# A change to a kernel

A Trainium2 kernel in raw Bass. Each change is traced through the code before it is run; then its result is given, and at the end why.

## The inputs

From the reference program:

~~~python
kernel_name = 'mk_seq_preln_d2_jaxref_r8_9b7748'
~~~

The reference program's inputs, by name, type and shape:

~~~text
L0_attn_x: float32 [1, 1024, 256]
L0_attn_Wq: float32 [256, 2048]
L0_attn_Wk: float32 [256, 2048]
L0_attn_Wv: float32 [256, 2048]
L0_attn_Wo: float32 [2048, 256]
L0_attn_betas: float32 [1, 16, 1, 128]
L0_ffn_gate_w: float32 [16, 256]
L0_ffn_w_gate_up: float32 [16, 256, 352]
L0_ffn_w_down: float32 [16, 176, 256]
L0_ffn_shared_gate_up: float32 [256, 704]
L0_ffn_shared_down: float32 [352, 256]
L1_attn_W_Q: float32 [256, 256]
L1_attn_W_K: float32 [256, 256]
L1_attn_W_V: float32 [256, 256]
L1_ffn_router_w: float32 [8, 256]
L1_ffn_gate_w: float32 [8, 176, 256]
L1_ffn_up_w: float32 [8, 176, 256]
L1_ffn_down_w: float32 [8, 256, 176]
~~~

## The kernel

This version passes the check below. Parts that the changes do not touch are left out, as marked.

~~~python
from contextlib import ExitStack
import concourse.bass as bass
from concourse import mybir
F32 = mybir.dt.float32
F32R = mybir.dt.float32r
BF16 = mybir.dt.bfloat16
I32 = mybir.dt.int32
ALU = mybir.AluOpType
ACT = mybir.ActivationFunctionType
AX = mybir.AxisListType
P = 128
T = 1024
D = 256
NT = T // P
KD = D // P
HALF = T // 2
TPH = NT // 2
EPS = 1e-5
H, DK, SEG = 16, 128, 64
NSEG = T // SEG
HQ = 4
NQ = H // HQ
GROUP = 2
MC = DK + 1
SCORE_SCALE = float(1.0 / DK ** 0.5)
GAMMA, SCALE_BASE = 0.96875, 64
# ... lines 27 to 34 left out
def table_columns(experts, picks):
    at, begin = {}, 0
    for name, n in (("upper", P), ("lane", P), ("full", NT), ("earlier", experts * experts),
                    ("block", blocks_of(experts, picks)), ("row", 1), ("tile", picks * NT),
                    ("spare", blocks_of(experts, picks)), ("rank", experts), ("one", 1), ("first", 1)):
        at[name] = begin, begin + n
        begin += n
    return at
def fr(ap):
    return ap.bitcast(F32)
class Norm:
# ... lines 46 to 63 left out
    def invert(self, pool, n, half):
        tiles = slice(half * TPH, (half + 1) * TPH)
# ... lines 66 to 68 left out
    def statistics(self, dve, n, half, loaded=None):
# ... lines 70 to 78 left out
        at = slice(half * TPH, (half + 1) * TPH)
        dve.tensor_scalar(self.var_eps[:, at], self.mean_var[:, at, 1], EPS, None, ALU.add)\
# ... lines 81 to 94 left out
    def high(self, act, n, half, banks):
        for k in range(KD):
            b = KD * half + k
            act.wait_ge(self.xT_done, 4 * n + b + 1)
            act.activation(self.xh[:, k, half * HALF:(half + 1) * HALF], banks[b][:, :], ACT.Copy)\
# ... lines 100 to 122 left out
class SharedTiles:
    def __init__(self, weights):
        self.weights = weights
        self.rows = [min(P, SHARED - j * P) for j in range(-(-SHARED // P))]
    def load(self, sp, stage, j, loaded):
        w, rows = self.weights, self.rows[j]
        gate = w["shared_gate_up"][:, j * P:j * P + rows]
        up = w["shared_gate_up"][:, SHARED + j * P:SHARED + j * P + rows]
        down = w["shared_down"][j * P:j * P + rows, :]
        for i, src in ((0, gate), (1, up)):
            dst = stage[:, i, :].rearrange("p (k n) -> p k n", k=KD)[:, :, 0:rows]
            sp.dma_start(dst, src.rearrange("(k p) n -> p k n", p=P)).then_inc(loaded, 16)
        sp.dma_start(stage[0:rows, 2, :], down).then_inc(loaded, 16)
# ... lines 136 to 143 left out
def delta_attention(nc, outer, norm, carried, x, ident, ident_ready, scratch, x_in, Wq, Wk, Wv, Wo, betas, mask_in,
                    place_in, next_tiles, signals):
    with ExitStack() as ctx:
# ... lines 147 to 154 left out
        L = [bank(f"local{i}") for i in range(2)]
# ... lines 156 to 158 left out
        w_high = [sb(f"w_high{i}", [P, KD, HQ * DK], F32R) for i in range(2)]
        w_low = [sb(f"w_low{i}", [P, KD, HQ * DK], F32R) for i in range(2)]
# ... lines 161 to 164 left out
        mask = sb("mask", [P, SEG])
        beta_t, beta_e = sb("beta_t", [P, H]), sb("beta_e", [P, H])
        beta, one_less_beta = sb("beta", [P, H]), sb("one_less_beta", [P, H])
        beta_q, one_less_q = sb("beta_q", [P, HQ]), sb("one_less_q", [P, HQ])
        start = sb("memory_start", [P, GROUP * MC])
        qT, kT = carried.space, sb("kT", [P, HQ, T])
        sqk = sb("sigma", [P, HQ, NT, 4, SEG])
        sk = [sb(f"sigma_k{i}", [P, HALF]) for i in range(2)]
        skt = sb("sigma_k_tokens", [P, HQ, NT, DK])
        v = sb("v", [P, NT, HQ * DK])
        read = sb("memory_reading", [P, 2, HQ, TPH, DK])
        att = sb("attT", [P, 2, HQ, HALF])
        mz = [sb(f"memory_copy{g}", [P, GROUP, MC]) for g in range(2)]
        nr = [sb(f"denominators{g}", [P, GROUP]) for g in range(2)]
        dl = [[sb(f"minus_delta{g}{par}", [P, GROUP, MC]) for par in range(2)] for g in range(2)]
        sm = sb("scores", [P, NT, SEG])
# ... lines 181 to 186 left out
        pTs = [x_space[:, (2 + i) * HALF:(3 + i) * HALF] for i in range(2)]
# ... lines 188 to 206 left out
        pT_ready, pTs_ready, bt_ready, bt_copied = (
# ... lines 208 to 213 left out
        norm.xn[0] = att[:, 0, :, :].rearrange("p h t -> p (h t)").rearrange("p (t d) -> p t d", d=D)
        norm_banks = [*A, *L]
        STAGES, STEPS = 2 * NQ, NSEG // 2
        early = SEG - SEG // NQ
# ... lines 218 to 233 left out
        def w_cols(w, turn):
            return w[:, bass.ts(turn, HQ * DK)].rearrange("(k p) n -> p k n", p=P)
        with nc.Block() as block:
            @block.sync
            def _(sp):
                x_tiles = x_in.rearrange("a (t p) n -> p (a t) n", p=P)
                for t in range(0, NT, 2):
                    sp.dma_start(x[:, t:t + 2, :], x_tiles[:, t:t + 2, :]).then_inc(x_loaded[t // 2], 16)
                sp.dma_start(w_staged[:, :, :], w_cols(Wq, 0)).then_inc(w_loaded, 16)
                sp.dma_start(mask[:, :], mask_in).then_inc(mask_loaded, 16)
                sp.dma_start(beta_t[:, :], betas).then_inc(beta_loaded, 16)
                def load_weights(w, turn, splits):
                    sp.wait_ge(low_done, splits)
                    sp.dma_start(w_staged[:, :, :], w_cols(w, turn)).then_inc(w_loaded, 16)
                def store_out(it, half, n):
                    tokens = scratch.rearrange("(b s q h m) d -> b s q h m d", b=2, s=STEPS, h=HQ, m=4)
                    sp.wait_ge(y_copied, n + 1)
                    for h in range(HQ):
                        sp.dma_start(tokens[half, :, bass.ds(it, 1), h, :, :],
                                     y_out[32 * h:32 * h + 32, :]).then_inc(y_stored, 16)
                for i, w in enumerate((Wk, Wv)):
                    sp.dma_start(at_start[i][:, :, :], w_cols(w, 0)).then_inc(start_loaded[i], 16)
                sp.dma_start(wo[:, :, :], Wo.rearrange("(i p) n -> p i n", p=P)).then_inc(wo_loaded, 16)
                load_weights(Wq, 0, 1)
                load_weights(Wk, 0, 4)
                def turn(it, first, last):
                    load_weights(Wv, it, 6 * it + 5)
                    if not first:
                        store_out(it - 1, 0, 2 * it - 2)
                    if not last:
                        load_weights(Wq, it + 1, 6 * it + 6)
                        load_weights(Wk, it + 1, 6 * it + 7)
                        load_weights(Wv, it + 1, 6 * it + 8)
                    if not first:
                        store_out(it - 1, 1, 2 * it - 1)
                    if not last:
                        load_weights(Wq, it + 1, 6 * it + 9)
                        load_weights(Wk, it + 1, 6 * it + 10)
                all_turns(sp, turn)
                sp.wait_ge(sigma_ready, 8 * STAGES)
                sp.dma_start(x[:, 0:TPH, :], x_tiles[:, 0:TPH, :]).then_inc(x_reloaded[0], 16)
                sp.wait_ge(sc_ready, 2 * STAGES)
                sp.dma_start(place[:, :, :], place_in).then_inc(place_loaded, 16)
                sp.wait_ge(y_stored, 64 * (STAGES - 2))
                of_segment = scratch.rearrange("(b t par r) d -> b par r t d", b=2, t=TPH, par=2)
                for par in range(2):
                    sp.dma_start(y_in[1][par * SEG:par * SEG + early, :, :], of_segment[1, par, 0:early, :, :])\
                      .then_inc(y_loaded[1], 16)
                next_tiles.load_first(sp, carried)
                sp.wait_ge(bt_ready, 4 * STAGES)
                sp.dma_start(x[:, TPH:NT, :], x_tiles[:, TPH:NT, :]).then_inc(x_reloaded[1], 16)
                store_out(NQ - 1, 0, STAGES - 2)
                sp.wait_ge(y_stored, 64 * (STAGES - 1))
                sp.dma_start(y_in[0], scratch.rearrange("(t p) d -> p t d", p=P)[:, 0:TPH, :]).then_inc(y_loaded[0], 16)
            @block.gpsimd
            def _(pool):
                pool.memset(ones[:, :], 1.0).then_inc(consts_set, 1)
                pool.memset(start[:, :], 0.0).then_inc(consts_set, 1)
                pool.wait_ge(consts_set, 2)
                pool.memset(start[:, :].rearrange("p (g c) -> p g c", g=GROUP)[:, :, DK:MC], -1.0 / DK)\
                    .then_inc(consts_set, 1)
                norm.set_power(pool)
                for half in range(2):
                    norm.invert(pool, 0, half)
                one = ones[:, 0:1].unsqueeze(2).to_broadcast([P, KD, DK])
                heads = [slice(h * DK, (h + 1) * DK) for h in range(HQ)]
                def split(i, n, start=None):
                    if start is not None:
                        pool.wait_ge(start_loaded[start], 16)
                        w_stage = at_start[start]
                    else:
                        pool.wait_ge(w_loaded, 16 * n - 32)
                        w_stage = w_staged
                    for of in heads:
                        last = pool.tensor_tensor(w_high[i][:, :, of], w_stage[:, :, of], one, ALU.mult)
                    last.then_inc(high_done, 1)
                    pool.wait_ge(high_done, n)
                    for of in heads:
                        last = pool.tensor_tensor(w_low[i][:, :, of], w_stage[:, :, of], fr(w_high[i][:, :, of]),
                                                  ALU.subtract)
                    last.then_inc(low_done, 1)
                def set_constants():
                    for g in range(2):
                        for par in range(2):
                            rows = slice(par * SEG, (par + 1) * SEG)
                            pool.wait_ge(consts_set, 3 + 2 * (2 * g + par))
                            pool.memset(dl[g][par][:, :, :], 0.0).then_inc(consts_set, 1)
                            pool.wait_ge(consts_set, 4 + 2 * (2 * g + par))
                            pool.memset(dl[g][par][rows, :, DK:MC], -1.0).then_inc(consts_set, 1)
                    pool.wait_ge(consts_set, 11)
                    pool.memset(probs[:, :, :], 0.0).then_inc(consts_set, 1)
                def shift_scores(n):
                    pool.wait_ge(max_ready, n + 1)
                    pool.tensor_tensor(sm[:, :, :], sm[:, :, :], mx[:, :].unsqueeze(2).to_broadcast([P, NT, SEG]),
                                       ALU.subtract).then_inc(shifted, 1)
                def probabilities(n, before=True):
                    pool.wait_ge(inv_ready, n + 1)
                    if before:
                        pool.wait_ge(pT_ready, 2 * n)
                    for par in range(2):
                        rows = slice(par * SEG, (par + 1) * SEG)
                        pool.tensor_tensor(probs[rows, :, par * SEG:(par + 1) * SEG], sm[rows, :, :],
                                           rs[rows, :].unsqueeze(2).to_broadcast([SEG, NT, SEG]), ALU.mult)\
# ... lines 337 to 367 left out
                with pool.Fori(0, STAGES - 3) as i:
                    stage(i + 1)
                stage(STAGES - 2, False, True, False)
                stage(STAGES - 1, False, False, False)
                norm.invert(pool, 1, 0)
            @block.tensor
            def _(pe):
# ... lines 375 to 384 left out
                def project(n, half, u, free=None, at_start=None):
# ... lines 386 to 398 left out
                    for k in range(KD):
                        if u < 8:
                            i, h = u // 4, u % 4
                            cols = slice(half * HALF, (half + 1) * HALF)
                            last = split3(pe, b[:, :],
                                          (w_high[i][:, k, h * DK:(h + 1) * DK], w_low[i][:, k, h * DK:(h + 1) * DK]),
                                          (xh[:, k, cols], xl[:, k, cols]), k == 0, k == KD - 1)
                        else:
                            j = half * TPH + u - 8
                            last = split3(pe, b[:, :], (xh[:, k, j * P:(j + 1) * P], xl[:, k, j * P:(j + 1) * P]),
                                          (w_high[0][:, k, :], w_low[0][:, k, :]), k == 0, k == KD - 1)
                    last.then_inc(proj_ready, 1)
                def turn_sigma_k(n, half, h, at_start=None):
                    b = A[SIGMA_K_BANK[h]] if at_start is None else at_start
                    if at_start is not None:
                        pass
                    elif h < 2:
                        pe.wait_ge(qk_copied, 8 * n + h + 7)
                    else:
                        pe.wait_ge(skt_copied, 4 * n + h)
                    pe.wait_ge(sigma_ready, 8 * n + h + 5)
                    for t in range(TPH):
                        last = pe.transpose(b[:, t * P:(t + 1) * P], sk[h % 2][:, t * P:(t + 1) * P], ident[:, :])
                    last.then_inc(skt_ready, 1)
                def seed(g):
                    pe.matmul(MM[g][:, 0:GROUP * MC], ident[:, :], start[:, :], start=True, stop=True,
                              skip_group_check=True).then_inc(upd_ready[g], 1)
                def read_memory(it, g, s):
                    pair, par = s // 2, s % 2
                    pe.wait_ge(mem_copied[g], 16 * it + s + 1)
                    for hh in range(GROUP):
                        last = pe.matmul(KQ[g][:, hh * MC:(hh + 1) * MC],
                                         sqk[:, GROUP * g + hh, pair, 2 * par:2 * par + 2, :], mz[g][:, hh, :],
                                         start=True, stop=True)
                    last.then_inc(kq_ready[g], 1)
                def update_memory(it, g, s):
                    pair, par = s // 2, s % 2
                    pe.wait_ge(dl_ready[g], 15 * it + s + 1)
                    for hh in range(GROUP):
                        last = pe.matmul(MM[g][:, hh * MC:(hh + 1) * MC], skt[:, GROUP * g + hh, pair, :],
                                         dl[g][par][:, hh, :], start=False, stop=True, skip_group_check=True)
                    last.then_inc(upd_ready[g], 1)
                def scores(n, half, pp):
                    for s in range(STEPS):
                        for hh in range(GROUP):
                            h, pair, par = GROUP * pp + hh, s // 2, s % 2
                            seg = slice((half * STEPS + s) * SEG, (half * STEPS + s + 1) * SEG)
                            at = (hh * TPH + pair) * SEG
                            last = pe.matmul(L[0][par * SEG:(par + 1) * SEG, at:at + SEG], qT[:, h, seg], kT[:, h, seg],
                                             start=True, stop=True)
                    last.then_inc(sc_ready, 1)
                def turn_probs(n, pp, hh):
# ... lines 451 to 462 stand in the diff
                        last = pe.transpose(L[READINGS_BANK[h]][:, t * P:(t + 1) * P], read[:, half, h, t, :], ident[:, :])
                    last.then_inc(at_ready, 1)
                def project_out(half, part):
                    rows = att[:, half, :, :].rearrange("p h t -> p (h t)")
                    for i in part:
                        last = pe.matmul(A[1][:, 0:D], rows[:, i::H], wo[:, i, :], start=(i == 0), stop=(i == H - 1))
                        if i == H - 1:
                            last.then_inc(wo_ready, 1)
                def slot(it, half, m, first, last):
                    n = 2 * it + half
                    ahead, behind = not (last and half), not (first and not half)
                    if m == 0:
                        if behind:
                            pe.wait_ge(bt_copied, 4 * n - 1)
                        scores(n, half, 0)
                    if m == 6:
                        if behind:
                            pe.wait_ge(att_ready, 4 * n - 1)
                        pe.wait_ge(masked, 2 * n + 1)
                        scores(n, half, 1)
                    if behind and m in READINGS_AT:
                        h = READINGS_AT[m]
                        if h == 0:
                            pe.wait_ge(bt_copied, 4 * n)
                            for g in range(2):
                                pe.wait_ge(read_ready[g], STEPS * n)
                        elif h == 2:
                            pe.wait_ge(masked, 2 * n + 1)
                        else:
                            pe.wait_ge(att_ready, 4 * n - 4 + (h + 1) // 2)
                        turn_reading(1 - half, h)
                    if m == 8:
                        pe.wait_ge(p_ready, 4 * n + 2)
                        pe.wait_ge(masked, 2 * n + 2)
                        turn_probs(n, 0, 0)
                        if behind:
                            pe.wait_ge(att_ready, 4 * n)
                        turn_probs(n, 0, 1)
                    if m == 12:
                        pe.wait_ge(p_ready, 4 * n + 4)
                        for hh in range(2):
# ... lines 504 to 511 stand in the diff
                                turn_sigma_k(n + 1, 1 - half, u)
                                continue
                            free = None
                            if u == 0:
                                free = v_copied, 4 * n + 4
                            elif u == 1:
                                free = (skt_copied, 4 * n + 4) if first else (y_copied, n - 1)
                            project(n + 1, 1 - half, u, free)
                    out_at = OUT_AT if ahead else LAST_OUT_AT
                    if behind and m in out_at:
                        if m == min(out_at):
                            pe.wait_ge(att_ready, 4 * n)
                            if ahead:
                                pe.wait_ge(skt_copied, 4 * n + 8)
                            else:
                                pe.wait_ge(y_copied, n - 1)
                        project_out(1 - half, out_at[m])
                def turn(it, first, last):
                    for half in range(2):
                        n = 2 * it + half
                        pe.wait_ge(sigma_ready, 8 * n + 8)
                        pe.wait_ge(skt_copied, 4 * n + 4)
                        for at in range(STEPS):
                            s = half * STEPS + at
                            read_memory(it, 0, s)
                            if s:
                                update_memory(it, 1, s - 1)
                            else:
                                seed(1)
                            slot(it, half, 2 * at, first, last)
                            read_memory(it, 1, s)
                            if s < NSEG - 1:
                                update_memory(it, 0, s)
                            elif not last:
                                seed(0)
                            slot(it, half, 2 * at + 1, first, last)
                norm.wait_split(pe, 0, 0)
                for i, (what, u) in enumerate(AT_START):
                    if i == 2:
                        norm.wait_split(pe, 0, 1)
                    if i >= 4:
                        wait_copied(*AT_START[i - 4])
                    if what == "turn":
                        turn_sigma_k(0, 0, u, norm_banks[i % 4])
                    else:
# ... lines 557 to 562 left out
                n = STAGES
                for h in range(HQ):
                    if h == 0:
                        pe.wait_ge(bt_copied, 4 * n)
# ... lines 567 to 575 left out
                pe.wait_ge(y_copied, STAGES)
                for t in range(TPH):
                    last = pe.matmul(L[t // 2][:, t % 2 * D:(t % 2 + 1) * D], place[:, t, :], y_out[:, :],
                                     start=True, stop=True)
                    if t % 2:
                        last.then_inc(placed, 1)
            @block.scalar
            def _(act):
                act.wait_ge(w_loaded, 16)
                act.activation(w_high[0][:, :, :], w_staged[:, :, :], ACT.Copy).then_inc(high_done, 1)
                for half in range(2):
                    norm.high(act, 0, half, norm_banks)
                act.wait_ge(beta_loaded, 16)
                act.activation(beta_e[:, :], beta_t[:, :], ACT.Exp, scale=-1.0).then_inc(beta_exp, 1)
                def copy_projection(n, half, u, at_start=None):
                    bank = A[PROJECT_BANK[u]] if at_start is None else at_start
                    act.wait_ge(proj_ready, 12 * n + u + 1)
                    if u < 8:
                        if u >= 2:
                            act.wait_ge(sigma_ready, 8 * n + u - 1)
                        act.activation(e[u % 2][:, :], bank[:, :], ACT.Exp)
                        act.activation((qT, kT)[u // 4][:, u % 4, half * HALF:(half + 1) * HALF], bank[:, :],
                                       ACT.Copy).then_inc(qk_copied, 1)
                    else:
                        act.activation(v[:, half * TPH + u - 8, :], bank[:, :], ACT.Copy).then_inc(v_copied, 1)
                def copy_sigma_k(n, half, h, at_start=None):
                    bank = A[SIGMA_K_BANK[h]] if at_start is None else at_start
                    act.wait_ge(skt_ready, 4 * n + h + 1)
                    act.activation(skt[:, h, half * TPH:(half + 1) * TPH, :],
                                   bank[:, :].rearrange("p (t c) -> p t c", t=TPH), ACT.Copy)\
                       .then_inc(skt_copied, 1)
                def copy_memory(it, g, n):
                    act.wait_ge(upd_ready[g], 16 * it + n + 1)
                    act.activation(mz[g][:, :, :], MM[g][:, 0:GROUP * MC].rearrange("p (h c) -> p h c", h=GROUP),
                                   ACT.Copy).then_inc(mem_copied[g], 1)
                def scale_reading(it, g, s):
                    half, pair, par = s // STEPS, s % STEPS // 2, s % 2
                    rows = slice(SEG, P) if par == 0 else slice(0, SEG)
                    act.wait_ge(nr_ready[g], 16 * it + s + 1)
                    for hh in range(GROUP):
                        last = act.activation(read[rows, half, GROUP * g + hh, pair, :],
                                              KQ[g][rows, hh * MC:hh * MC + DK], ACT.Copy, scale=nr[g][rows, hh:hh + 1])
                    last.then_inc(read_ready[g], 1)
                def exp_scores(n, pp):
                    act.wait_ge(shifted, 2 * n + pp + 1)
                    act.activation(sm[:, :, :], sm[:, :, :], ACT.Exp).then_inc(exp_ready, 1)
                def copy_probs(n, pp):
                    for hh in range(2):
# ... lines 624 to 634 stand in the diff
                    act.wait_ge(wo_ready, n + 1)
                    act.activation(y_out[:, :], A[1][:, 0:D], ACT.Copy).then_inc(y_copied, 1)
                def copy_ahead(it, half, m, last):
                    n = 2 * it + half
                    if not (last and half):
                        for what, u in AHEAD_AT.get(m - 1, ()):
                            (copy_sigma_k if what == "turn" else copy_projection)(n + 1, 1 - half, u)
                def slot(it, half, m, first, last):
                    n = 2 * it + half
                    if m == 0 and not first:
                        copy_out(n - 2, None)
                    if m in (4, 9):
                        exp_scores(n, m // 8)
                    if m in (9, 13):
                        copy_probs(n, (m - 9) // 4)
                    if m in (11, 15):
                        if m == 11 and not half:
                            act.wait_ge(beta_q_set, it + 1)
                        scale_local(n, half, (m - 11) // 4)
                def turn(it, first, last):
                    for half in range(2):
                        for at in range(STEPS):
                            s = half * STEPS + at
                            copy_ahead(it, half, 2 * at, last)
                            copy_memory(it, 1, s)
                            scale_reading(it, 0, s)
                            slot(it, half, 2 * at, first, last)
                            copy_ahead(it, half, 2 * at + 1, last)
                            if s < NSEG - 1:
                                copy_memory(it, 0, s + 1)
                            elif not last:
                                copy_memory(it, 0, NSEG)
                            scale_reading(it, 1, s)
                            slot(it, half, 2 * at + 1, first, last)
                for i, (what, u) in enumerate(AT_START):
                    (copy_sigma_k if what == "turn" else copy_projection)(0, 0, u, norm_banks[i % 4])
                copy_memory(0, 0, 0)
                all_turns(act, turn)
                copy_out(STAGES - 2)
                copy_out(STAGES - 1)
            @block.vector
            def _(dve):
                for half in range(2):
                    norm.statistics(dve, 0, half, x_loaded)
                for half in range(2):
# ... lines 680 to 691 left out
                def by_segment(t, par):
                    return t.rearrange("p (a b c) -> p a b c", b=2, c=SEG)[:, :, par, :]
                def sigma(n, half, u):
# ... lines 695 to 705 left out
                    for par in range(2):
                        block_at = 1 + par if i == 0 else 3 * par
                        out = sqk[:, h, half * TPH:(half + 1) * TPH, block_at, :]
                        if i:
                            last = dve.tensor_copy(out, by_segment(sk[h % 2][:, :], par))
                        else:
                            last = dve.scalar_tensor_tensor(out=out, in0=by_segment(natural, par), scalar=0.0,
                                                            in1=by_segment(e[u % 2][:, :], par), op0=ALU.max, op1=ALU.add)
                    last.then_inc(sigma_ready, 1)
                def step(it, g, s):
                    pair, par = s // 2, s % 2
                    rows = slice(par * SEG, (par + 1) * SEG)
                    dve.wait_ge(kq_ready[g], 16 * it + s + 1)
                    both = KQ[g][:, 0:GROUP * MC].rearrange("p (h c) -> p h c", h=GROUP)
                    dve.reciprocal(nr[g][:, :], both[:, :, DK]).then_inc(nr_ready[g], 1)
# ... lines 721 to 723 left out
                    for hh in range(GROUP):
                        h = GROUP * g + hh
                        last = dve.scalar_tensor_tensor(
                            out=dl[g][par][rows, hh, 0:DK], in0=KQ[g][rows, hh * MC:hh * MC + DK],
                            scalar=nr[g][rows, hh:hh + 1], in1=v[rows, pair, h * DK:(h + 1) * DK],
                            op0=ALU.mult, op1=ALU.subtract)
                    last.then_inc(dl_ready[g], 1)
                def mask_scores(n, before):
# ... lines 732 to 734 left out
                    dve.scalar_tensor_tensor(
                        out=sm[:, :, :], in0=L[0][:, :].rearrange("p (a c) -> p a c", a=NT), scalar=SCORE_SCALE,
                        in1=mask[:, :].unsqueeze(1).to_broadcast([P, NT, SEG]), op0=ALU.mult, op1=ALU.add)\
# ... lines 738 to 745 left out
                def add_reading(n, half, h):
                    dve.wait_ge(at_ready, 4 * n + h + 1)
                    src = L[READINGS_BANK[h]][:, :].rearrange("p (a b c) -> p a b c", b=2, c=SEG)
                    dst = att[:, half, h, :].rearrange("p (a b c) -> p a b c", b=2, c=SEG)
                    for par in range(2):
                        last = dve.scalar_tensor_tensor(
                            out=dst[:, :, par, :], in0=src[:, :, 1 - par, :], scalar=beta_q[:, h:h + 1],
                            in1=dst[:, :, par, :], op0=ALU.mult, op1=ALU.add)
                    last.then_inc(att_ready, 1)
                def set_beta(it):
                    dve.tensor_scalar(beta_q[:, :], beta[:, bass.ts(it, HQ)], 1.0, None, ALU.mult)
                    dve.tensor_scalar(one_less_q[:, :], one_less_beta[:, bass.ts(it, HQ)], 1.0, None, ALU.mult)\
# ... lines 758 to 773 left out
                def turn(it, first, last):
                    for half in range(2):
                        dve.wait_ge(v_copied, 8 * it + 4 * half + 4)
                        for at in range(STEPS):
                            for g in range(2):
                                step(it, g, half * STEPS + at)
                                slot(it, half, 2 * at + g, first, last)
# ... lines 781 to 787 left out
                for h in range(HQ):
                    add_reading(STAGES - 1, 1, h)
# ... lines 790 to 796 left out
                for par in range(2):
                    rows = slice(par * SEG, par * SEG + early)
                    dve.tensor_tensor(x[rows, TPH:NT, :], x[rows, TPH:NT, :], y_in[1][rows, :, :], ALU.add)\
# ... lines 800 to 802 left out
                for b in range(2):
                    dve.wait_ge(placed, b + 1)
                    at = slice(TPH + 2 * b, TPH + 2 * b + 2)
                    dve.tensor_tensor(x[:, at, :], x[:, at, :], L[b][:, :].rearrange("p (t d) -> p t d", d=D), ALU.add)
def sparse_layer(nc, outer, norm, carried, x, ident, ident_ready, tag, experts, picks, w, tiles=None, next_w=None,
                 out=None, signals=()):
    with ExitStack() as ctx:
# ... lines 810 to 815 left out
        E, K, KT = experts, picks, picks * NT
        NB = blocks_of(E, K)
        shared = tiles is not None
        units = 2 * len(tiles.rows) if shared else 0
        N = 1 if shared else 3
        BEHIND = 4 if out is None else 0
        RING, ROW = (4, D) if out is None else (8, 2 * D)
# ... lines 823 to 826 left out
        SLOTS = slice(COUNTS + (NT + 1) * E, COUNTS + (NT + 1) * E + 2 * NB)
        xh, xl = norm.xh, norm.xl
        rows = nc.dram_tensor(f"rows_{tag}", (T, ROW), F32).ap()
# ... lines 830 to 835 left out
        at = table_columns(E, K)
        def const(name):
            lo, hi = at[name]
# ... lines 839 to 859 left out
        before, begin = sb("before", [P, E, E]), sb("begin", [P, E])
# ... lines 861 to 916 left out
        with nc.Block() as block:
            @block.sync
            def _(sp):
# ... lines 920 to 922 left out
                if out is not None:
                    for half in range(2):
                        sp.dma_start(rows[half * HALF:(half + 1) * HALF, D:2 * D].rearrange("(t p) d -> p t d", p=P),
# ... lines 926 to 945 left out
            def _(pool):
                if shared:
# ... lines 948 to 955 left out
                    last = tiles.rows[2]
# ... lines 957 to 985 left out
                def gather(b):
                    pool.indirect_dma_start(
                        out=xs[b % RING][:, :], out_offset=None, in_=rows[:, :],
# ... lines 989 to 1016 left out
            def _(pe):
                pe.wait_ge(ident_ready, 2)
                norm.turn(pe, N, 0, acc)
                def logits(half):
                    if half == 0:
                        pe.wait_ge(router_split if shared else router_loaded, 1 if shared else 16)
                    if shared:
                        norm.wait_split(pe, N, half)
                    else:
                        pe.wait_ge(turned_done, KD * half + KD)
                    for t in range(half * TPH, (half + 1) * TPH):
                        tok = slice(t * P, (t + 1) * P)
                        if shared:
                            to = R[:, 2 * t * E:2 * (t + 1) * E]
                        else:
                            to = R[:, t * E:(t + 1) * E]
                        for k in range(KD):
                            if shared:
                                pe.matmul(to, xh[:, k, tok], router_split3[:, k, :, :].rearrange("p a e -> p (a e)"),
                                          start=k == 0, stop=False, skip_group_check=True)
                                last = pe.matmul(to[:, 0:E], xl[:, k, tok], router_split3[:, k, 0, :],
                                                 start=False, stop=k == KD - 1, skip_group_check=True)
                            else:
                                last = pe.matmul(to, turned[:, k, tok], router[:, k, :], start=k == 0, stop=k == KD - 1)
                    last.then_inc(l_ready, 1)
                def project(n, i):
                    q, half = n // 2, n % 2
                    count, cols = tiles.rows[q], slice(half * HALF, (half + 1) * HALF)
# ... lines 1045 to 1050 left out
                    for k in range(KD):
                        of = slice(k * P, k * P + count)
# ... lines 1053 to 1058 left out
                def down(n):
                    q, half = n // 2, n % 2
                    count = tiles.rows[q]
                    pe.wait_ge(hl_done, n + 1)
                    d = (w_high[q][0:count, 2, :], w_low[q][0:count, 2, :])
                    for t in range(TPH):
                        tok = slice(t * P, (t + 1) * P)
# ... lines 1066 to 1103 left out
                        last = pe.transpose(XT[b % 2][:, k * P:(k + 1) * P], xs[b % RING][:, k * P:(k + 1) * P],
                                            ident[:, :])
                    last.then_inc(xt_ready, 1)
                def block_gate_up(b, first):
                    pe.wait_ge(xt_copied, b + 1)
                    if b >= 2:
                        pe.wait_ge(block_gated, b - 1)
                    for k in range(KD):
                        last = pe.matmul(GU[b % 2][:, 0:2 * INTER], xT[b % 2][:, k, :],
                                         flat[:, bass.ds(first + k * 2 * INTER, 2 * INTER)],
                                         start=k == 0, stop=k == KD - 1)
                    last.then_inc(gu_ready, 1)
                def turn_hidden(b):
                    pe.wait_ge(block_gated, b + 1)
                    if b >= 2:
                        pe.wait_ge(ht_copied, b - 1)
                    for k in range(KD):
                        last = pe.transpose(HT[b % 2][:, k * P:(k + 1) * P], h[b % 2][:, k * P:(k + 1) * P], ident[:, :])
                    last.then_inc(ht_ready, 1)
                def block_down(b, first):
                    pe.wait_ge(ht_copied, b + 1)
                    if b >= 2:
                        pe.wait_ge(y_copied, b - 1)
                    for k, count in enumerate((P, INTER - P)):
                        last = pe.matmul(Y[b % 2][:, 0:D], hT[b % 2][0:count, k, :],
                                         flat[0:count, bass.ds(first + 4 * INTER + k * D, D)],
                                         start=k == 0, stop=k == 1)
                    last.then_inc(y_ready, 1)
                if shared:
                    norm.wait_split(pe, N, 0)
                    project(0, 0)
                    norm.turn(pe, N, 1, acc)
                    project(0, 1)
                    logits(0)
                    logits(1)
                    gate_up(1)
                    down(0)
                    count_tokens()
                    gate_up(2)
                    down(1)
                    gate_up(3)
                    down(2)
                    gate_up(4)
                    number_slots()
                    down(3)
                    gate_up(5)
# ... lines 1150 to 1157 stand in the diff
                def find_weights(b):
                    return pe.value_load(weight_at[b:b + 1, 0:1], min_val=0, max_val=(E - 1) * WIDE)
                if out is not None:
                    number_shares()
                turn_rows(0)
                turn_rows(1)
                if shared:
                    down(5)
                pe.wait_ge(experts_ready, 1)
                firsts = {b: find_weights(b) for b in range(2)}
                pe.wait_ge(weights_loaded, 16 * E)
                for b in range(NB + 2):
                    if b < NB:
                        block_gate_up(b, firsts[b])
                    if b + 2 < NB:
                        firsts[b + 2] = find_weights(b + 2)
                        turn_rows(b + 2)
                    if shared and b == 1:
                        pe.wait_ge(added, 4)
                    if 0 <= b - 1 < NB:
                        turn_hidden(b - 1)
                    if b >= 2:
                        block_down(b - 2, firsts[b - 2])
            @block.scalar
            def _(act):
                def store_rows(half):
                    act.wait_ge(norm.xn_done, NT * N + (half + 1) * TPH)
                    act.dma_start(rows[half * HALF:(half + 1) * HALF, 0:D].rearrange("(t p) d -> p t d", p=P),
                                  norm.xn[N][:, half * TPH:(half + 1) * TPH, :]).then_inc(rows_stored, 16)
                def silu(n):
                    half, count = n % 2, tiles.rows[n // 2]
                    act.wait_ge(g_ready, n + 1)
                    act.activation(sg[half][0:count, :], G[0:count, :], ACT.Silu).then_inc(silu_done, 1)
                def high(n):
                    half, count = n % 2, tiles.rows[n // 2]
                    act.wait_ge(h1_done, n + 1)
                    if n >= 2:
                        act.wait_ge(down_done, n - 1)
                    act.activation(h_high[half][0:count, :], ht[half][0:count, :], ACT.Copy).then_inc(hh_done, 1)
                def copy_turned(half):
                    for k in range(KD):
                        b = KD * half + k
                        act.wait_ge(norm.xT_done, 4 * N + b + 1)
                        act.activation(turned[:, k, half * HALF:(half + 1) * HALF], acc[b][:, :], ACT.Copy)\
                           .then_inc(turned_done, 1)
                if shared:
                    act.wait_ge(carried.tile_loaded[0], 48)
                    act.activation(w_high[0][:, :, :], stage[0][:, :, :], ACT.Copy).then_inc(high_done, 1)
# ... lines 1206 to 1221 left out
                def copy_rows(b):
# ... lines 1223 to 1225 left out
                    act.activation(xT[b % 2][:, :, :], XT[b % 2][:, 0:D].rearrange("p (k c) -> p k c", k=KD), ACT.Copy)\
# ... lines 1227 to 1232 left out
                def copy_result(b):
# ... lines 1234 to 1236 left out
                    act.activation(ys[b % RING][:, :], Y[b % 2][:, 0:D], ACT.Copy).then_inc(y_copied, 1)
# ... lines 1238 to 1251 left out
            def _(dve):
# ... lines 1253 to 1340 left out
                def hidden(n):
                    half, count = n % 2, tiles.rows[n // 2]
# ... lines 1343 to 1346 left out
                def hidden_low(n):
                    half, count = n % 2, tiles.rows[n // 2]
# ... lines 1349 to 1452 left out
def retention(nc, outer, norm, carried, x, ident, ident_ready, tables, decay_in, join_last):
    with ExitStack() as ctx:
# ... lines 1455 to 1471 left out
        att = [sb(f"att{i}", [P, T - i * P]) for i in range(NT)]
# ... lines 1473 to 1482 left out
        with nc.Block() as block:
# ... lines 1484 to 1514 left out
            def _(pe):
                pe.wait_ge(ident_ready, 2)
                norm.turn(pe, 2, 0, B[0:4])
                def project(u):
# ... lines 1519 to 1521 left out
                    cols = slice(half * HALF, (half + 1) * HALF)
# ... lines 1523 to 1556 left out
                def output(i):
                    pe.wait_ge(v_copied, 4)
                    pe.wait_ge(att_done, chunks_to[i])
                    for j in range(i, NT):
                        last = pe.matmul(B[4 + j // 2][:, j % 2 * D:(j % 2 + 1) * D], att[i][:, (j - i) * P:(j - i + 1) * P],
# ... lines 1562 to 1570 left out
            def _(act):
                act.wait_ge(w_loaded[0], 16)
                act.activation(w_high[0][:, :, :], w_stage[0][:, :, :], ACT.Copy).then_inc(high_done, 1)
                for half in range(2):
                    norm.high(act, 2, half, B[0:4])
                def high(u):
                    qk, half = units[u]
                    act.wait_ge(turn_done, 2 * u + 2)
                    act.activation(qk_high[qk][:, :, half * HALF:(half + 1) * HALF], turned[u % 2][:, :, :], ACT.Copy)\
                       .then_inc(qk_high_done, 1)
                def copy_v(b):
                    act.wait_ge(v_ready, 2 * b + 2)
                    act.activation(v[:, 2 * b:2 * b + 2, :], B[4 + b][:, :].rearrange("p (t d) -> p t d", t=2), ACT.Copy)\
# ... lines 1584 to 1593 left out
            def _(dve):
# ... lines 1595 to 1601 left out
                def products(u):
                    qk, half = units[u]
                    cols = slice(half * HALF, (half + 1) * HALF)
# ... lines 1605 to 1612 left out
                def low(u):
                    qk, half = units[u]
                    cols = slice(half * HALF, (half + 1) * HALF)
# ... lines 1616 to 1626 left out
                def decay_scores(i):
                    for n, (tile, c, w) in enumerate(chunks):
                        if tile == i:
                            dve.wait_ge(s_ready, n + 1)
                            at = c - i * P
                            dve.tensor_tensor(att[i][:, at:at + w], B[n % 4][:, 0:w], decay[:, at:at + w], ALU.mult)\
# ... lines 1633 to 1675 left out
def routing_table(np, experts, picks):
# ... lines 1677 to 1690 left out
    at = table_columns(experts, picks)
    return np.concatenate([parts[n] for n in at], axis=1)
def shape_constants(np):
    s = np.arange(P)[:, None] % SEG
    tables = {"causal_mask": np.where(np.arange(SEG)[None, :] <= s, 0.0, -LARGE)}
    row, per_turn = np.arange(P), SEG // NQ
    head, segment, m = row // 32, row % 32 // 4, row % 4
    place = np.zeros((P, TPH, P))
    place[row, segment // 2, segment % 2 * SEG + (NQ - 1) * per_turn + 4 * head + m] = 1.0
# ... lines 1700 to 1702 left out
    scale = scale_vec[:, None] ** (pos / np.float32(SCALE_BASE))[None, :]
    angle = pos[None, :] * (np.float32(1) / np.float32(10000) ** (pair / np.float32(P)))[:, None]
    for name, sc in (("q", scale), ("k", np.float32(1) / scale)):
# ... lines 1706 to 1711 left out
def layouts(np, inputs):
# ... lines 1713 to 1717 left out
    a["betas_by_head"] = np.asarray(inputs["L0_attn_betas"]).reshape(H, DK).T
# ... lines 1719 to 1722 left out
    for n, gate_up, down in ((0, gate_up0, down0), (1, gate_up1, down1)):
        e = gate_up.shape[0]
        rows = np.zeros((e, 2, P, D), np.float32)
        rows.reshape(e, 2 * P, D)[:, 0:INTER] = down
        a[f"experts{n}"] = np.concatenate([
            gate_up.reshape(e, KD, P, 2 * INTER).transpose(0, 2, 1, 3).reshape(e, P, KD * 2 * INTER),
            rows.transpose(0, 2, 1, 3).reshape(e, P, 2 * D)], axis=2)
# ... lines 1730 to 1744 left out
~~~

## The check

Each version is built for the chip and then run in the instruction-level simulator with its race detector on. The run must end, and the outputs must be finite and agree with the reference within bounds. A version can fail by a data race, a semaphore race, a deadlock, NaN or inf, wrong values, a read of memory that it has not written, or a refusal by the build. The simulator fills memory that was never written with NaN and refuses most reads of bytes that still belong to an earlier tile.

## Change 1, to the kernel above

~~~diff
--- before.py
+++ after.py
@@ -451,12 +451,16 @@
                     for t in range(TPH):
                         last = pe.transpose(L[hh][:, t * P:(t + 1) * P], probs[:, hh * TPH + t, :], ident[:, :])
                     last.then_inc(pT_ready, 1)
-                def local(n, half, pp, hh):
-                    h = GROUP * pp + hh
-                    pe.wait_ge(pTs_ready, 4 * n + h + 1)
-                    for t in range(TPH):
-                        last = pe.matmul(L[hh][:, t * P:(t + 1) * P], v[:, half * TPH + t, h * DK:(h + 1) * DK],
-                                         pTs[hh][:, t * P:(t + 1) * P], start=True, stop=True)
+                def local(n, half, pp):
+                    pe.wait_ge(pTs_ready, 4 * n + GROUP * pp + GROUP)
+                    for hh in range(GROUP):
+                        h = GROUP * pp + hh
+                        for t in range(TPH):
+                            for par in range(2):
+                                rows, at = slice(par * SEG, (par + 1) * SEG), (hh * TPH + t) * SEG
+                                last = pe.matmul(L[par][:, at:at + SEG], v[rows, half * TPH + t, h * DK:(h + 1) * DK],
+                                                 pTs[hh][rows, t * P + par * SEG:t * P + (par + 1) * SEG],
+                                                 start=True, stop=True)
                     last.then_inc(bt_ready, 1)
                 def turn_reading(half, h):
                     for t in range(TPH):
@@ -504,8 +508,7 @@
                             pe.wait_ge(bt_copied, 4 * n + hh + 1)
                             turn_probs(n, 1, hh)
                     if m in (10, 14):
-                        for hh in range(2):
-                            local(n, half, (m - 10) // 4, hh)
+                        local(n, half, (m - 10) // 4)
                     if ahead:
                         for what, u in AHEAD_AT.get(m, ()):
                             if what == "turn":
@@ -624,11 +627,15 @@
                         act.wait_ge(pT_ready, 4 * n + 2 * pp + hh + 1)
                         act.activation(pTs[hh][:, :], L[hh][:, :], ACT.Copy).then_inc(pTs_ready, 1)
                 def scale_local(n, half, pp):
-                    for hh in range(2):
-                        h = GROUP * pp + hh
-                        act.wait_ge(bt_ready, 4 * n + h + 1)
-                        act.activation(att[:, half, h, :], L[hh][:, :], ACT.Copy, scale=one_less_q[:, h:h + 1])\
-                           .then_inc(bt_copied, 1)
+                    act.wait_ge(bt_ready, 2 * n + pp + 1)
+                    for par in range(2):
+                        for hh in range(GROUP):
+                            h = GROUP * pp + hh
+                            last = act.activation(
+                                att[:, half, h, :].rearrange("p (t a c) -> p t a c", a=2, c=SEG)[:, :, par, :],
+                                L[par][:, hh * TPH * SEG:(hh + 1) * TPH * SEG].rearrange("p (t c) -> p t c", c=SEG),
+                                ACT.Copy, scale=one_less_q[:, h:h + 1])
+                        last.then_inc(bt_copied, 1)
                 def copy_out(n, first=False):
                     if not first:
                         act.wait_ge(y_stored, 64 * n)
@@ -1150,8 +1157,8 @@
                     down(4)
                     pe.wait_ge(silu_done, units)
                 else:
+                    logits(0)
                     norm.turn(pe, N, 1, acc)
-                    logits(0)
                     logits(1)
                     count_tokens()
                     number_slots()
~~~

### Trace

1. The diff in order.
 - `local(n, half, pp)` on PE: one wait on `pTs_ready`; the matmuls are split into two 64-row halves that write `L[par][:, at:at + SEG]`; one `bt_ready` increment per call instead of one per `hh`.
 - PE `slot`: at `m in (10, 14)` it makes one call where there were two.
 - Scalar `scale_local`: one wait `bt_ready >= 2 * n + pp + 1`, four strided copies from `L[par]` to `att`, and one `bt_copied` increment per `par`.
 - `sparse_layer` PE, the non-shared path: `logits(0)` moves ahead of `norm.turn(pe, N, 1, acc)`.

2. Operands of the new matmuls. `v[rows, half * TPH + t, h * DK:(h + 1) * DK]` is 64 partitions by 128 columns, and `pTs[hh][rows, t * P + par * SEG:...]` is 64 partitions by 64 columns. Both start at partition 0 or 64, so contraction is over 64 rows. The output has 128 partitions by 64 columns, `at = (hh * 4 + t) * 64`, which runs from 0 to 448. The last run ends at 512, exactly one 2 KiB fp32 bank. The probabilities are block-diagonal: `probs` is zeroed and only `probs[rows, :, par * SEG:(par + 1) * SEG]` is written. Dropping the off-diagonal half therefore removes only zero products. Shapes and values agree.

3. Could the two row tiles collide in PSUM? The Trainium skill's PSUM page says TensorE writes from different row tiles must not be in one bank at the same time. Here par 0 always writes `L[0]` and par 1 always writes `L[1]`, separate banks. Within one row tile, groups are disjoint columns with `start=True, stop=True`, so no later accumulation depends on a cleared bit. Closed by `L[par]`.

4. Overwriting of the turned probabilities. `L[0]` and `L[1]` hold transposes that Scalar copies to `pTs[0]` and `pTs[1]`, each with a `pTs_ready` increment. For n=0, pp=0 the new wait is 0+0+2=2; for pp=1 it is 4; for n=7, pp=1 it is 28+2+2=32. Each requires both copies, so both banks are read before either is written. Closed by `pe.wait_ge(pTs_ready, 4 * n + GROUP * pp + GROUP)`.

5. Reuse of the banks and of `pTs` afterwards. At m=12 PE waits `bt_copied, 4 * n + hh + 1` and then transposes into `L[hh]`. For n=0 the first `bt_copied` increment follows both par=0 copies, which free all of `L[0]`; the second frees `L[1]`. That matches hh=0 and hh=1. Any `bt_copied` of this stage implies that all 16 matmuls of pp=0 are done, so `pTs` may be rewritten. The total remains 2 per call, 4 per stage, so `bt_copied, 4 * n` and `4 * n - 1` remain reachable. For `4 * n - 1`, the third increment of the previous stage means `L[0]` of pp=1 is free, and `scores(n, half, 0)` writes only `L[0]`. This holds.

6. The `scale_local` copy. The destination `att[:, half, h, :]` viewed as `(t a c)` with a=2, c=64 has t=4; `[:, :, par, :]` is [128, 4, 64]. The source is `L[par][:, hh * 256:(hh + 1) * 256]` viewed as [128, 4, 64]. The column `(hh * 4 + t) * 64 + c` maps to token `t * 128 + par * 64 + c`, as the matmul wrote it. All of `att` for h is covered by the two par passes. Its later readers: `turn_reading` at h=0 waits `bt_copied, 4 * n`, the full stage, and `add_reading` follows it through `at_ready`.

7. The count of `bt_ready`. PE `turn` calls `slot` for `2 * at` and `2 * at + 1`, at=0..7, so m runs 0..15 and meets 10 and 14 once each. That is two `local` calls per stage, each with one `last.then_inc(bt_ready, 1)`. Stage 0 ends at 2, stage 3 at 8, stage 7 at 16. With NQ=4, `STAGES = 2 * NQ` is 8. Scalar's waits are `2 * n + pp + 1`: 1 for n=0 pp=0, 8 for n=3 pp=1, 16 for n=7 pp=1. Scalar is consistent.

8. Does anyone else wait on `bt_ready`? The sync block has `sp.wait_ge(bt_ready, 4 * STAGES)`, just before `sp.dma_start(x[:, TPH:NT, :], x_tiles[:, TPH:NT, :]).then_inc(x_reloaded[1], 16)`. No hunk changes it. Its threshold is 32, the old total of 4 per stage over 8 stages. The new total is 16. Could an unprinted line add the other 16? In the earlier code the pairs (`4 * n + h + 1` in `scale_local`, top value 32) match the old `local` increments alone exactly, so no other producer fits; extra increments would have let those waits pass early.

9. What follows from that wait. SP is in order in this block, so after it the `x[:, TPH:NT, :]` reload, `store_out(NQ - 1, 0, STAGES - 2)`, and the `y_in[0]` load are never issued. The `y_stored` wait of `64 * (STAGES - 1)` is behind it too. `copy_out(STAGES - 1)` on Scalar waits `y_stored, 64 * n` with n=7, that is 448; the final store for stage 6 is the one that SP never issues, so only 384 arrives. Scalar stops there as well, and then PE at `pe.wait_ge(y_copied, STAGES)`. The block does not end.

10. The sparse-layer move. `logits(0)` in the non-shared path waits `router_loaded` 16 and `turned_done` KD. `copy_turned(0)` needs `xT_done` up to `4 * N + 2`, given by `norm.turn(pe, N, 0, acc)`, which is issued earlier. The second half's transposes are not required for half 0, so no cycle appears. The banks behind `R` and `acc` are in left-out lines; nothing printed shows a clash.

11. Weighing. Steps 2 to 6 show the new matmuls, banks and copies in order, and step 10 shows no fault. The certain fault is step 8: SP waits for 32 on a semaphore that stops at 16, on every schedule. Nothing certain is met earlier, and the wrong count makes a wait too long, not too early, so no race comes of it. The forecast is a hang at the end of the first attention block.

Verdict before the run: it deadlocks (chance of passing: 3 in 100).

### Result

The version deadlocked.

~~~text
DeadlockException: Deadlock detected!
simulate(): machine quiescent with 32 timeline(s) still parked — deadlock:
  core 0 I-215: parked on SemWait { wait: SyncWait { sync_type: semaphore, id: 161, ant_name: Some("local_ready"), wait_mode: sem_ge_imm, wait_value: Some(32), wait_reg: None }, receive_overhead_ns: 0 }
  core 0 I-2733: parked on SemWait { wait: SyncWait { sync_type: semaphore, id: 166, ant_name: Some("out_copied"), wait_mode: sem_ge_imm, wait_value: Some(8), wait_reg: None }, receive_overhead_ns: 29 }
  core 0 I-3841: parked on SemWait { wait: SyncWait { sync_type: semaphore, id: 167, ant_name: Some("out_stored"), wait_mode: sem_ge_imm, wait_value: Some(448), wait_reg: None }, receive_overhead_ns: 4 }
  core 0 I-489: parked on SemWait { wait: SyncWait { sync_type: semaphore, id: 103, ant_name: Some("var_eps_done"), wait_mode: sem_ge_imm, wait_value: Some(3), wait_reg: None }, receive_overhead_ns: 35 }
  core 0 I-5023: parked on SemWait { wait: SyncWait { sync_type: semaphore, id: 171, ant_name: Some("out_loaded0"), wait_mode: sem_ge_imm, wait_value: Some(16), wait_reg: None }, receive_overhead_ns: 7 }
[cut]
~~~

## Trying a fix

Step 8 found it: `local_ready`, wait 32, is SP's unchanged `sp.wait_ge(bt_ready, 4 * STAGES)`; the total is now 16. `out_stored` 448 and `out_copied` 8 are step 9's followers. SP needs the new total; doubling PE's increments would upset Scalar's waits. The message is cut.

~~~diff
--- before.py
+++ after.py
@@ -281,5 +281,5 @@
                       .then_inc(y_loaded[1], 16)
                 next_tiles.load_first(sp, carried)
-                sp.wait_ge(bt_ready, 4 * STAGES)
+                sp.wait_ge(bt_ready, 2 * STAGES)
                 sp.dma_start(x[:, TPH:NT, :], x_tiles[:, TPH:NT, :]).then_inc(x_reloaded[1], 16)
                 store_out(NQ - 1, 0, STAGES - 2)
~~~

The last `local` call brings `bt_ready` to 16, so SP still reloads the second half of `x`, where `pTs` lies, only after the last matmul that reads `pTs`. The stores then proceed and lift `y_stored` to 448. The remaining risk is what the hang hid: the moved `logits(0)` with its left-out banks, and the 64-row matmuls' values. The printed waits and index arithmetic agree, so a pass is likely. Chance of passing: 89 in 100.

The patched version passed the check.

The run confirms that 16 is a total `bt_ready` reaches and that the block now ends; the patched version was not run on a chip. It cures the fault: SP still waits for the last `local`, and the patch gives up no part of the change. That `pTs` lies in the reloaded half of `x` rests on the left-out line for `x_space`, so it is likely, not shown. No other printed place needs mending.

## Why change 1 failed

The rule is in the code: a wait threshold must be one that the increments can reach. Before the change, `local` raised `bt_ready` once per `hh`, 4 per stage, so SP's line was right and held the reload of `x[:, TPH:NT, :]` until the last `local` was done. A chip would hang too (not run): the Trainium skill's page on debugging hangs lists an unsatisfiable semaphore wait among the usual causes.

The trace in hindsight. Step 8 decided it, with the count from step 7, and step 9 named the stops of Scalar and PE that the message shows.

Step 6 is false where it says "Its later readers: `turn_reading` at h=0": `turn_reading` transposes `read[:, half, h, t, :]`. The printed readers of `att` are `add_reading` and `project_out`.

Step 8 inferred that left-out lines add no further `bt_ready` increments; the parked wait at 32 bears that out. Step 10 left the banks of `R` and `acc` open, since they are not printed; the patched version keeps that move, so the check found no fault there.

To carry over. When a change merges several semaphore increments into one, recount the value after each increment as well as the total, and compare them with every wait on that semaphore on every engine, including the waits outside the edited hunks, such as those of an engine that issues DMAs.
